# A change to a kernel

A Trainium2 kernel in Tile. Each change is traced through the code before it is run; then its result is given, and at the end why.

## The inputs

The reference program's inputs, by name, type and shape:

~~~text
x: float32 [1, 256, 512]
ctx_2048: float32 [1, 4096, 512]
L0_xattn_wq: float32 [512, 2048]
L0_xattn_wk: float32 [512, 512]
L0_xattn_wv: float32 [512, 512]
L0_xattn_wo: float32 [2048, 512]
L0_xattn_wk_ctx: float32 [512, 512]
L0_xattn_wv_ctx: float32 [512, 512]
L0_xattn_q_norm_w: float32 [128]
L0_xattn_k_norm_w: float32 [128]
L0_attn_W_in: float32 [2320, 512]
L0_attn_conv_w: float32 [1280, 4]
L0_attn_conv_b: float32 [1280]
L0_attn_dt_bias: float32 [16]
L0_attn_A_log: float32 [16]
L0_attn_D: float32 [16]
L0_attn_norm_weight: float32 [1024]
L0_attn_W_out: float32 [512, 1024]
L0_ffn_gate_w: float32 [512, 32]
L0_ffn_wg: float32 [32, 512, 192]
L0_ffn_wu: float32 [32, 512, 192]
L0_ffn_wd: float32 [32, 192, 512]
L0_ffn_sg: float32 [512, 384]
L0_ffn_su: float32 [512, 384]
L0_ffn_sd: float32 [384, 512]
~~~

## The kernel

This version passes the check below. Parts that the changes do not touch are left out, as marked.

~~~python
from contextlib import ExitStack
import numpy as np
import concourse.bass as bass
import concourse.tile as tile
from concourse import mybir
from concourse.ap import dram_disjoint_views
from concourse.masks import make_identity
from concourse._compat import with_exitstack
FP = mybir.dt.float32
U32 = mybir.dt.uint32
I32 = mybir.dt.int32
AF = mybir.ActivationFunctionType
# ... lines 13 to 15 left out
P = 128
L = 256
NT = L // P
DM = 512
KD = DM // P
T = 4096
CK = 512
NC = T // CK
NH = 16
NKV = 4
REP = NH // NKV
HD = 128
HALF = HD // 2
SCALE = 1.0 / float(np.sqrt(HD))
THETA = 10000.0
MASKED = -1.0e30
# ... lines 32 to 45 left out
REST = FE - P
NP = NE // 2
WGU = KD * 2 * FE
NHELD = 5
HEAD = 4
TAIL = 6
ROUNDS = L // P
def rope_tables():
    inv = (1.0 / np.float32(THETA) ** (np.arange(0, HD, 2, dtype=np.float32) / np.float32(HD))).astype(np.float32)
    freqs = np.outer(np.arange(L, dtype=np.float32), inv).astype(np.float32)
    return np.stack([np.cos(freqs), np.sin(freqs)], axis=1).astype(np.float32)
@with_exitstack
def perceiver_layer(ctx: ExitStack, tc: tile.TileContext, a: dict, out: bass.AP):
    nc = tc.nc
    V, S, G, TE = nc.vector, nc.scalar, nc.gpsimd, nc.tensor
# ... lines 61 to 75 stand in the diff
    V.tensor_tensor(nb[:, 0:1], nb[:, 0:1], nb[:, 1:2], ALU.mult)
    small_scores = const.tile([1, 1], I32, name="small_scores")
    V.tensor_scalar(small_scores, nb[:, 0:1], BOUND / float(np.sqrt(HD)), None, ALU.is_le)
    ident = const.tile([P, P], FP, name="ident")
    make_identity(nc, ident)
    ones = const.tile([P, P], FP, name="ones")
    G.memset(ones, 1.0)
    mhalf = const.tile([P, NH], FP, name="mhalf")
    G.memset(mhalf, -0.5)
    cmask = const.tile([P, P], FP, name="cmask")
    G.memset(cmask, 0.0)
    G.affine_select(out=cmask, in_=cmask, compare_op=ALU.is_ge, fill=MASKED, base=0,
                    pattern=[[-1, P]], channel_multiplier=1)
    upper = const.tile([P, P], FP, name="upper")
    G.memset(upper, 1.0)
    G.affine_select(out=upper, in_=upper, compare_op=ALU.is_ge, fill=0.0, base=0,
                    pattern=[[1, P]], channel_multiplier=-1)
# ... lines 93 to 104 stand in the diff
        kvp = ctx.enter_context(tc.tile_pool(name="kvp", bufs=2))
        keep = ctx.enter_context(tc.tile_pool(name="keep", bufs=1))
        xn = keep.tile([P, NT, DM], FP, name="xn")
        xT = keep.tile([P, KD, L], FP, name="xT")
        oacc = keep.tile([P, NT, NKV, REP * P], FP, name="oacc")
        lacc = keep.tile([P, NT, NKV, REP * P], FP, name="lacc")
        conv_w = keep.tile([P, XCT, CONV], FP, name="conv_w")
        conv_b = keep.tile([P, XCT], FP, name="conv_b")
        norm_w = keep.tile([P, DIT], FP, name="norm_w")
        dt_bias, a_log, d_bc, ea = (keep.tile([P, SH], FP, name=n) for n in ("dt_bias", "a_log", "d_bc", "ea"))
        i8 = keep.tile([P, NT, 8], U32, name="i8")
        row = keep.tile([P, NT, TOPK], U32, name="row")
        row_y = keep.tile([P, NT, TOPK], U32, name="row_y")
        most = keep.tile([1, 1], FP, name="most")
        crowded = keep.tile([1, 1], I32, name="crowded")
        def carve(tl, *shapes):
            dims = " ".join(f"d{i}" for i in range(len(tl.shape) - 1))
            tl = tl if len(tl.shape) == 2 else tl.rearrange(f"p {dims} -> p ({dims})")
            out, at = [], 0
            for shape in shapes:
                n = int(np.prod(shape))
                v = tl[:, at:at + n]
                at += n
                if len(shape) == 2:
                    v = v.rearrange("p (a b) -> p a b", b=shape[1])
                elif len(shape) == 3:
                    v = v.rearrange("p (a b c) -> p a b c", b=shape[1], c=shape[2])
                out.append(v)
            assert at <= tl.shape[1]
            return out
        def ring(views):
            state = [0]
            def take():
                state[0] += 1
                return views[(state[0] - 1) % len(views)]
            return take
        def wpiece(src, name):
            n = src.shape[1]
            w = wpool.tile([P, KD, 512], FP, tag="w", name=name)
            nc.sync.dma_start(w[:, :, :n], src.rearrange("(k p) n -> p k n", p=P))
            return w
        def power_half(dst, src, scale, eps, n):
            v = small.tile([P, NH], FP, tag="pv", name="pv")
            V.tensor_scalar(v[:, :n], src, scale, eps, ALU.mult, ALU.add)
            G.tensor_tensor(dst, v[:, :n], mhalf[:, :n], ALU.pow)
        def layernorm(t):
            st = small.tile([P, 6], FP, tag="bn", name="bn")
            V.bn_stats(st, x_sb[:, t, :])
            mv = small.tile([P, 2], FP, tag="mv", name="mv")
            V.bn_aggr(mv, st)
            rs = small.tile([P, 1], FP, tag="rs", name="rs")
            power_half(rs, mv[:, 1:2], 1.0, 1e-5, 1)
            V.tensor_scalar(xn[:, t, :], x_sb[:, t, :], mv[:, 0:1], rs, ALU.subtract, ALU.mult)
        def turn_xn(t, tp):
            for k in range(KD):
                TE.transpose(tp[:, k * P:(k + 1) * P], xn[:, t, k * P:(k + 1) * P], ident)
            V.tensor_copy(xT[:, :, t * P:(t + 1) * P], tp.rearrange("p (k n) -> p k n", k=KD))
        def project(ps, lhs, rhs_of):
            for k in range(KD):
                TE.matmul(ps, lhs(k), rhs_of(k), start=(k == 0), stop=(k == KD - 1))
        actx = ctx.enter_context(ExitStack())
        pool = lambda name, bufs, **kw: actx.enter_context(tc.tile_pool(name=name, bufs=bufs, **kw))
# ... lines 167 to 172 left out
        qT = qp.tile([P, NT, NH, P], FP, tag="qT", name="qT")
        aT = qT
        ctx_tiles = {0: ctx0}
        def load_ctx(c):
            ct = ctxp.tile([P, KD, CK], FP, tag="ctx", name="ctx")
            nc.sync.dma_start(ct, a["ctxT"][:, c * CK:(c + 1) * CK].rearrange("(k p) n -> p k n", p=P))
            ctx_tiles[c] = ct
        wk = wpiece(a["wk"], "wk")
        wq = [wpiece(a["wq"][:, 0:512], "wq0")]
        wv = wpiece(a["wv"], "wv")
        wq += [wpiece(a["wq"][:, j * 512:(j + 1) * 512], f"wq{j}") for j in range(1, 4)]
        load_ctx(1)
        def head_rms(raw, r):
            sq = krp.tile([P, REP, HD], FP, tag="sq", name="sq")
            G.tensor_tensor(sq, raw, raw, ALU.mult)
            ss = small.tile([P, REP], FP, tag="ss", name="ss")
# ... lines 189 to 195 stand in the diff
            kv[c + 1] = (kT, v)
            kns = {}
            def key_piece(i):
                ps = ps_mm.tile([P, 512], FP, tag="mm", name="ps_k")
                project(ps, lambda k: ct[:, k, i * P:(i + 1) * P], lambda k: wkc[:, k, :])
                raw = krp.tile([P, NKV, HD], FP, tag="kraw", name="kraw")
                S.copy(raw, ps.rearrange("p (h d) -> p h d", d=HD))
                r = small.tile([P, REP], FP, tag="r", name="r")
                head_rms(raw, r)
                kn = krp.tile([P, NKV, HD], FP, tag="kn", name="kn")
                G.tensor_tensor(kn, raw, r.unsqueeze(2).to_broadcast([P, NKV, HD]), ALU.mult)
                kns[i] = kn
            def key_transpose(i):
                tp = ps_tp.tile([P, NKV, P], FP, tag="tp", name="kTp")
                kn = kns.pop(i)
                for h in range(NKV):
                    TE.transpose(tp[:, h, :], kn[:, h, :], ident)
                S.activation(kT[:, :, i * P:(i + 1) * P], tp, AF.Copy, scale=kw_col)
# ... lines 214 to 258 stand in the diff
            o = norm_rope(ps.rearrange("p (h d) -> p h d", d=HD), t, tb)
            def turn():
                tp = ps_tp.tile([P, REP, P], FP, tag="tp", name="selfT")
                for h in range(REP):
                    TE.transpose(tp[:, h, :], o[:, h, :], ident)
                S.copy(dst, tp)
            return turn
# ... lines 266 to 290 stand in the diff
            e0, e1 = n * per, min((n + 1) * per, ROUNDS * NE)
            nc.sync.dma_start(xg[e0 * P:e1 * P, :].rearrange("(e p) d -> p e d", p=P),
                              xn[:, 0:1, :].to_broadcast([P, e1 - e0, DM]))
            if n == 0:
                for y in (ye, ye2):
                    nc.sync.dma_start(y[(NE - TAIL) * P:, :].rearrange("(e p) d -> p e d", p=P),
                                      xn[:, 0:1, :].to_broadcast([P, TAIL + 1, DM]))
        S.dma_start(conv_w, a["conv_w"])
        S.dma_start(conv_b, a["conv_b"])
        S.dma_start(norm_w, a["norm_weight"])
        for v, name in ((dt_bias, "dt_bias"), (a_log, "A_log"), (d_bc, "D")):
            S.dma_start(v, a[name].partition_broadcast(P))
        wo = [wpiece(a["wo"][j * 512:(j + 1) * 512, :], f"wo{j}") for j in range(4)]
        w_x0, w_x1 = (wpiece(a["W_inT"][:, c0:c0 + 512], f"w_in{c0}") for c0 in (1024, 1536))
        heads4 = lambda g: slice(g * REP, (g + 1) * REP)
        def keys_of(s, t):
            return t + 1 if s == 0 else CK // P
        def bounded_attention(beside):
            pp = pool("pp", 4)
            bq = small.tile([P, 3], FP, tag="bq", name="bq", bufs=1)
            V.tensor_reduce(bq[:, 0:1], qw_bc, AX.X, ALU.max, apply_absolute_value=True)
            V.tensor_reduce(bq[:, 1:2], kw_bc, AX.X, ALU.max, apply_absolute_value=True)
            shift = bq[:, 2:3]
            V.tensor_scalar(shift, bq[:, 0:1], bq[:, 1:2], -float(np.sqrt(HD)), ALU.mult, ALU.mult)
            V.tensor_scalar(shift, shift, BOUND, None, ALU.add)
            outs = {}
            def scores(s, g, t, i):
                kT, _ = kv[s]
                sc = ps_sc.tile([P, REP * P], FP, tag="sc", name="scT")
                TE.matmul(sc, kT[:, g, i * P:(i + 1) * P], qT[:, t, heads4(g), :].rearrange("p h q -> p (h q)"),
                          start=True, stop=True)
                pr = pp.tile([P, REP * P], FP, tag="pr", name="prT")
                S.activation(pr, sc, AF.Exp, bias=shift, scale=SCALE)
                if s == 0 and i == t:
                    p3 = pr.rearrange("p (h q) -> p h q", q=P)
                    V.tensor_tensor(p3, p3, upper.unsqueeze(1).to_broadcast([P, REP, P]), ALU.mult)
# ... lines 327 to 329 left out
                else:
                    V.tensor_tensor(la, la, pr, ALU.add)
                return pr
            def values(s, g, t, i, pr):
                _, v = kv[s]
                n = keys_of(s, t)
                if i == 0:
                    outs[g, t] = ps_o.tile([P, REP * P], FP, tag="o", name="oT")
                TE.matmul(outs[g, t], v[:, i, g * HD:(g + 1) * HD], pr, start=(i == 0), stop=(i == n - 1))
                if i == n - 1:
                    ov = oacc[:, t, g, :]
                    if s == 0:
                        V.tensor_copy(ov, outs.pop((g, t)))
                    else:
                        V.tensor_tensor(ov, outs.pop((g, t)), ov, ALU.add)
                    if s == NC:
                        ps = ps_sc.tile([P, REP * P], FP, tag="sc", name="ps_l")
                        TE.matmul(ps, ones, lacc[:, t, g, :], start=True, stop=True)
                        rl = lacc[:, t, g, :]
                        V.reciprocal(rl, ps)
                        V.tensor_tensor(aT[:, t, heads4(g), :].rearrange("p h q -> p (h q)"), ov, rl, ALU.mult)
            pending = []
            for s in range(NC + 1):
                if s < NC:
                    steps = [(s, g, t, i) for g in range(NKV) for t in range(NT) for i in range(keys_of(s, t))]
                else:
                    steps = [(s, g, t, i) for t in range(NT) for g in range(NKV) for i in range(keys_of(s, t))]
                extra = []
                if 0 < s < NC:
                    extra = context_steps(s)
                    if s + 1 < NC:
                        extra.append(lambda: load_ctx(s + 1))
# ... lines 362 to 367 stand in the diff
                    if s < NC:
                        while done < len(extra) * (n + 1) // len(steps):
                            extra[done]()
                            done += 1
                    elif n > len(steps) // NT + 1:
                        for f in beside():
                            f()
            for p in pending:
                values(*p)
        def general_attention():
            with ExitStack() as gctx:
                stp = gctx.enter_context(tc.tile_pool(name="gstp", bufs=2))
                ps_s2 = gctx.enter_context(tc.tile_pool(name="ps_s2", bufs=1, space=PSUM))
                room = carve(lacc, (2, CK), (2, CK), *[(CK // P, P)] * 3)
                take_pr, take_pt = ring(room[0:2]), ring(room[2:5])
# ... lines 383 to 388 stand in the diff
                            f()
                        clear(s - 1)
                        if s + 1 < NC:
                            load_ctx(s + 1)
                    kT, v = kv[s]
                    st = {k: stp.tile([P, NU], FP, tag=k, name=f"g{k}") for k in ("m", "neg", "l", "corr", "sum")}
                    stats[s] = st
                    for t in range(NT):
                        nk = keys_of(s, t)
                        width = nk * P
                        for hp in range(NH // 2):
                            i0 = t * NH + hp * 2
                            cols = slice(i0, i0 + 2)
                            g = hp * 2 // REP
                            sc = ps_s2.tile([P, 2, CK], FP, tag="sc2", name="sc")
                            for j in range(2):
                                TE.matmul(sc[:, j, :width], qT[:, t, hp * 2 + j, :], kT[:, g, :width],
                                          start=True, stop=True)
                            if s == 0:
                                V.tensor_tensor(sc[:, :, width - P:width], sc[:, :, width - P:width],
                                                cmask.unsqueeze(1).to_broadcast([P, 2, P]), ALU.add)
                                V.tensor_reduce(st["m"][:, cols], sc[:, :, :width], AX.X, ALU.max)
                            else:
                                mx = small.tile([P, 2], FP, tag="mx", name="mx")
                                V.tensor_reduce(mx, sc[:, :, :width], AX.X, ALU.max)
                                V.tensor_tensor(st["m"][:, cols], stats[s - 1]["m"][:, cols], mx, ALU.max)
                            V.tensor_scalar(st["neg"][:, cols], st["m"][:, cols], -SCALE, None, ALU.mult)
# ... lines 416 to 420 left out
                            if s > 0:
                                d = small.tile([P, 2], FP, tag="d", name="d")
                                V.tensor_tensor(d, stats[s - 1]["m"][:, cols], st["m"][:, cols], ALU.subtract)
                                S.activation(st["corr"][:, cols], d, AF.Exp, scale=SCALE)
                            pts = []
                            for j in range(2):
                                tp = ps_tp.tile([P, CK // P, P], FP, tag="tp", name="pT")
# ... lines 428 to 430 left out
                                (V.tensor_copy if j == 0 else S.copy)(pt[:, :nk, :], tp[:, :nk, :])
                                pts.append(pt)
                            pv = ps_mm.tile([P, 2, HD], FP, tag="mm", name="pv")
                            for j in range(2):
                                for i in range(nk):
                                    TE.matmul(pv[:, j, :], pts[j][:, i, :], v[:, i, g * HD:(g + 1) * HD],
# ... lines 437 to 439 left out
                            else:
                                for j in range(2):
                                    oj = o_sb[:, t, hp * 2 + j, :]
                                    V.scalar_tensor_tensor(oj, oj, st["corr"][:, i0 + j:i0 + j + 1], pv[:, j, :],
                                                           ALU.mult, ALU.add)
                    if s == 0:
                        V.tensor_copy(st["l"], st["sum"])
                    else:
                        V.tensor_tensor(st["l"], stats[s - 1]["l"], st["corr"], ALU.mult)
                        V.tensor_tensor(st["l"], st["l"], st["sum"], ALU.add)
                rl = stp.tile([P, NU], FP, tag="corr", name="grl")
                V.reciprocal(rl, stats[NC]["l"])
                for t in range(NT):
                    for hq in range(NH // 4):
                        i0 = t * NH + hq * 4
                        ov = o_sb[:, t, hq * 4:hq * 4 + 4, :]
                        V.tensor_tensor(ov, ov, rl[:, i0:i0 + 4].unsqueeze(2).to_broadcast([P, 4, HD]), ALU.mult)
# ... lines 457 to 459 left out
                        S.copy(aT[:, t, hq * 4:hq * 4 + 4, :], tp)
        ps_o = pool("ps_oT", 2, space=PSUM) if bounded else None
        m = {}
        banks = ring([(ps_mm, "mm")])
# ... lines 464 to 466 left out
        def mamba_memory():
            m["lm"], = carve(ctxp.tile([P, KD, CK], FP, tag="ctx", name="lm"), (SH, P))
            m["w_bcd"] = ctxp.tile([P, KD, CK], FP, tag="ctx", name="w_bcd")
            nc.sync.dma_start(m["w_bcd"][:, :, 0:272], a["W_inT"][:, 2048:2320].rearrange("(k p) n -> p k n", p=P))
            m["ru"] = ring([krp.tile([P, REP, HD], FP, tag="sq", name="ru") for _ in range(2)])
            off = [krp.tile([P, REP, HD], FP, tag="kn", name="off") for _ in range(2)]
            m["off"] = ring([o.rearrange("p h d -> p (h d)") for o in off])
            gu = krp.tile([P, REP, HD], FP, tag="kraw", name="gu")
            m["sh"] = krp.tile([P, REP, HD], FP, tag="kraw", name="sh").rearrange("p h d -> p (h d)")
            for t, (tag, shape) in enumerate((("kT", [P, NKV, CK]), ("v", [P, CK // P, NKV * HD]))):
                tl = kvp.tile(shape, FP, tag=tag, name=f"xc{t}")
                names = ("vdt", "nab", "u", "z", "z2", "ser", "dt", "dA", "acs", "tot", "decay", "e1")
                m["xc", t], *sm = carve(tl, (XCT, P), *[(SH,)] * len(names))
                m.update({(n, t): v for n, v in zip(names, sm)})
                m["gu", t] = gu[:, t, :]
                m["kv", t] = tl
            m["xraw"], = carve(lacc[:, 0], (XCT, P + CONV - 1))
            m["zs"] = wvc.rearrange("p (t k) n -> p t (k n)", t=NT)
            m["xt"] = wkc.rearrange("p (t k) n -> p t (k n)", t=NT)
            m["xdt"] = ctx0.rearrange("p (t k) n -> p t (k n)", t=NT)
            m["xdd"], m["s0"], m["y", 0], m["yT", 0] = carve(qT, (DI,), (DI,), (DI,), (DIT, P))
            m["y", 1], m["yT", 1] = carve(qT, (DI,), (DIT, P))
            G.memset(m["xraw"][:, :, 0:CONV - 1], 0.0)
            S.activation(ea, a_log, AF.Exp)
        heads = lambda ap: ap.rearrange("p (h e) -> p h e", e=SP)
        tok = lambda t: slice(t * P, (t + 1) * P)
        def project_out(t):
            def piece(j):
                if j == 0:
                    m["ps_o", t] = bank("ps_o")
                for h in range(4 * j, 4 * j + 4):
                    TE.matmul(m["ps_o", t], aT[:, t, h, :], wo[j][:, h % 4, :], start=(h == 0), stop=(h == NH - 1))
                if j == 3:
                    V.tensor_tensor(x_sb[:, t, :], m["ps_o", t], x_sb[:, t, :], ALU.add)
                    layernorm(t)
            return [lambda j=j: piece(j) for j in range(4)]
        def steps_of(t):
            vdt, nab, u, z, z2, ser, dt, dA, acs = (m[n, t] for n in ("vdt", "nab", "u", "z", "z2", "ser", "dt", "dA", "acs"))
            def product():
# ... lines 506 to 508 left out
                V.tensor_tensor(vdt, ps[:, 0:SH], dt_bias, ALU.add)
# ... lines 510 to 512 left out
            def series():
                V.tensor_scalar(z, u, 2.0, None, ALU.add)
# ... lines 515 to 518 left out
                for d in (13, 11, 9, 7, 5, 3):
                    V.scalar_tensor_tensor(ser, ser, 1.0 / d, z2, ALU.add, ALU.mult)
                V.scalar_tensor_tensor(ser, ser, 1.0, z, ALU.add, ALU.mult)
                V.tensor_scalar(vdt, vdt, 0.0, None, ALU.max)
                V.scalar_tensor_tensor(dt, ser, 2.0, vdt, ALU.mult, ALU.add)
                V.scalar_tensor_tensor(dA, dt, -1.0, ea, ALU.mult, ALU.mult)
            def sums():
# ... lines 526 to 530 left out
                if t == 0:
                    V.tensor_tensor(m["decay", 0], ps[:, SH:2 * SH], acs, ALU.subtract)
# ... lines 533 to 536 left out
        def decays(t):
            def piece(q):
                ru = m["ru"]()
                dA = m["dA", t]
                G.tensor_tensor(ru, upper.unsqueeze(1).to_broadcast([P, 4, P]),
                                dA[:, q * 4:q * 4 + 4].unsqueeze(2).to_broadcast([P, 4, P]), ALU.mult)
# ... lines 543 to 545 left out
                for h in range(4):
                    hh = q * 4 + h
                    V.tensor_scalar(lm[:, hh, :], pb[:, h * P:(h + 1) * P], m["acs", t][:, hh:hh + 1], 0.0,
                                    ALU.subtract, ALU.min)
                S.activation(lm[:, q * 4:q * 4 + 4, :], lm[:, q * 4:q * 4 + 4, :], AF.Exp)
            return [lambda q=q: piece(q) for q in range(4)]
        def channels(t):
            xc, xraw = m["xc", t], m["xraw"]
            def piece(ct):
                w, c0 = ((w_x0, ct * P) if ct < 4 else (w_x1, (ct - 4) * P) if ct < 8 else (m["w_bcd"], (ct - 8) * P))
                ps = bank("ps_xbc")[:, 0:P]
                project(ps, lambda k: w[:, k, c0:c0 + P], lambda k: xT[:, k, tok(t)])
                xb = xraw[:, ct, :]
                y = xc[:, ct, :]
                S.copy(xb[:, CONV - 1:], ps)
                S.activation(y, ps, AF.Identity, bias=conv_b[:, ct:ct + 1], scale=conv_w[:, ct, CONV - 1:CONV])
                for j in range(CONV - 1):
                    w = conv_w[:, ct, j:j + 1]
                    if ct % 4 == 3:
                        tap = small.tile([P, P], FP, tag="tap", name="tap", bufs=3)
                        S.activation(tap, xb[:, j:j + P], AF.Copy, scale=w)
                        G.tensor_tensor(y, y, tap, ALU.add)
                    else:
                        V.scalar_tensor_tensor(y, xb[:, j:j + P], w, y, ALU.mult, ALU.add)
            def active():
                S.activation(xc, xc, AF.Silu)
                if t + 1 < NT:
                    G.tensor_copy(xraw[:, :, 0:CONV - 1], xraw[:, :, P:P + CONV - 1])
            return [lambda ct=ct: piece(ct) for ct in range(XCT)], active
        def gates(t):
            def piece(j):
                ps = bank("ps_z")
                project(ps, lambda k: xT[:, k, tok(t)], lambda k: w_z[j][:, k, :])
                S.activation(m["zs"][:, t, j * 512:(j + 1) * 512], ps, AF.Silu)
            return [lambda j=j: piece(j) for j in range(2)]
        def tokens_back(t):
            xc, xt, xdt = m["xc", t], m["xt"][:, t, :], m["xdt"][:, t, :]
            def piece(q):
# ... lines 584 to 586 left out
                cols = slice(q * 512, (q + 1) * 512)
                S.copy(xt[:, cols], tp)
                V.tensor_tensor(heads(xdt[:, cols]), heads(xt[:, cols]),
                                m["dt", t][:, q * 8:q * 8 + 8].unsqueeze(2).to_broadcast([P, 8, SP]), ALU.mult)
            return [lambda q=q: piece(q) for q in range(2)]
        def mixing(t):
            def piece():
# ... lines 594 to 596 left out
                for q in range(4):
                    lq = m["lm"][:, q * 4:q * 4 + 4, :]
                    (V if q % 2 else G).tensor_tensor(lq, lq, m["gu", t].unsqueeze(1).to_broadcast([P, 4, P]), ALU.mult)
            return piece
        def within(t):
            def piece(j):
                m["py", t, j] = py = ps_o.tile([P, REP * P], FP, tag="o", name="ps_yd")
# ... lines 604 to 607 left out
        def state():
# ... lines 609 to 612 left out
            for j in range(2):
                cols = slice(j * 512, (j + 1) * 512)
                G.tensor_tensor(heads(m["xdd"][:, cols]), heads(m["xdt"][:, 0, cols]),
                                m["decay", 0][:, j * 8:j * 8 + 8].unsqueeze(2).to_broadcast([P, 8, SP]), ALU.mult)
                ps = bank("ps_s0")
                TE.matmul(ps, b0, m["xdd"][:, cols], start=True, stop=True)
                S.copy(m["s0"][:, cols], ps)
        def carried(t):
            def piece(j):
                cols = slice(j * 512, (j + 1) * 512)
                po = bank("ps_off")
                TE.matmul(po, m["xc", t][:, XCT - 1, :], m["s0"][:, cols], start=True, stop=True)
                m["off", t, j] = off = m["off"]()
                V.tensor_tensor(heads(off), heads(po),
                                m["e1", t][:, j * 8:j * 8 + 8].unsqueeze(2).to_broadcast([P, 8, SP]), ALU.mult)
            return [lambda j=j: piece(j) for j in range(2)]
        def assemble(t):
            y, zs = m["y", t], m["zs"][:, t, :]
            for j in range(2):
                cols = slice(j * 512, (j + 1) * 512)
                G.tensor_tensor(heads(y[:, cols]), heads(m["xt"][:, t, cols]),
                                d_bc[:, j * 8:j * 8 + 8].unsqueeze(2).to_broadcast([P, 8, SP]), ALU.mult)
                if t > 0:
                    G.tensor_tensor(y[:, cols], y[:, cols], m["off", t, j], ALU.add)
            for j in range(2):
                cols = slice(j * 512, (j + 1) * 512)
                V.tensor_tensor(y[:, cols], m["py", t, j], y[:, cols], ALU.add)
                V.tensor_tensor(y[:, cols], y[:, cols], zs[:, cols], ALU.mult)
            ss = small.tile([P, 1], FP, tag="ssy", name="ssy")
            S.activation(m["xdt"][:, t, :], y, AF.Square, accum_out=ss)
            m["ry", t] = ry = small.tile([P, 1], FP, tag="ry", name="ry")
            power_half(ry, ss, 1.0 / DI, 1e-5, 1)
        def turn_y(t):
            y, yT = m["y", t], m["yT", t]
            for q in range(2):
# ... lines 648 to 650 left out
                V.tensor_tensor(yT[:, q * 4:q * 4 + 4, :], tp.rearrange("p (i n) -> p i n", n=P),
                                norm_w[:, q * 4:q * 4 + 4].unsqueeze(2).to_broadcast([P, 4, P]), ALU.mult)
        def mamba_out(t):
# ... lines 654 to 656 left out
            V.scalar_tensor_tensor(x_sb[:, t, :], ps, m["ry", t], x_sb[:, t, :], ALU.mult, ALU.add)
            layernorm(t)
        def routing_memory():
            r = carve(lacc[:, 1], (P,), (P,), (NE,), (NT, NE), (NT, NE), (NT, NE), (NT, NE), (NT, NE), (NT, 8), (NT, 8),
                      (NT, TOPK), (NT, TOPK), (NT,), (NT * TOPK, NE), (FT, L))
            names = ("iota", "before", "first", "gate", "ev", "mask", "rank", "dst", "m8", "idx", "rowf", "w8", "den", "hot", "act")
            m.update(zip(names, r))
            m["hot"] = m["hot"].rearrange("p (t k) e -> p t k e", t=NT)
            G.iota(m["iota"], pattern=[[1, P]], base=0, channel_multiplier=0, allow_small_or_imprecise_dtypes=True)
            V.tensor_scalar(m["first"], m["iota"][:, 0:NE], float(P), None, ALU.mult)
            V.tensor_tensor(m["before"], upper, ident, ALU.subtract)
        def route(t):
# ... lines 669 to 674 left out
            V.tensor_tensor(ev, ev, sc, ALU.add)
            S.activation(sc, sc, AF.Exp)
            S.activation(ev, ev, AF.Exp)
            V.tensor_scalar(ev, ev, 1.0, None, ALU.add)
# ... lines 679 to 683 left out
            V.tensor_tensor(m["hot"][:, t], m["iota"][:, 0:NE].unsqueeze(1).to_broadcast([P, TOPK, NE]),
                            m["idx"][:, t, 0:TOPK].unsqueeze(2).to_broadcast([P, TOPK, NE]), ALU.is_equal)
            V.tensor_reduce(m["mask"][:, t, :], m["hot"][:, t].rearrange("p k e -> p e k"), AX.X, ALU.add)
        def scatter(t):
            for k in range(TOPK):
                G.indirect_dma_start(
                    out=xg_rows[t * TOPK + k], in_=xn[:, t, :], in_offset=None,
                    out_offset=bass.IndirectOffsetOnAxis(ap=row[:, t, k:k + 1], axis=0))
        def rows_of(t):
# ... lines 693 to 698 left out
            V.tensor_scalar(dst, rank, float(P), float((NE - 1) * P), ALU.is_ge, ALU.mult)
            V.tensor_tensor(dst, dst, rank, ALU.add)
            V.tensor_tensor(dst, dst, m["first"], ALU.add)
            V.tensor_tensor(hot, hot, dst.unsqueeze(1).to_broadcast([P, TOPK, NE]), ALU.mult)
            V.tensor_reduce(m["rowf"][:, t, :], hot, AX.X, ALU.add)
# ... lines 704 to 708 left out
        def shares():
# ... lines 710 to 714 left out
            V.tensor_reduce(m["den"], m["m8"][:, :, 0:TOPK], AX.X, ALU.add)
            V.tensor_scalar(m["den"], m["den"], 1e-20, None, ALU.add)
            V.reciprocal(m["den"], m["den"])
            V.tensor_tensor(m["w8"], m["m8"][:, :, 0:TOPK], m["den"].unsqueeze(2).to_broadcast([P, NT, TOPK]), ALU.mult)
        def shared_hidden(t):
# ... lines 720 to 726 left out
            def turn():
                tp = bank("ps_sh")[:, 0:FSH].rearrange("p (j n) -> p j n", n=P)
                for j in range(FT):
                    TE.transpose(tp[:, j, :], m["sh"][:, j * P:(j + 1) * P], ident)
                S.copy(m["act"][:, :, tok(t)], tp)
            return product, turn
        def shared_down(t):
# ... lines 734 to 736 left out
            V.tensor_tensor(x_sb[:, t, :], ps, x_sb[:, t, :], ALU.add)
# ... lines 738 to 742 left out
        def load_into(*tiles):
            for tl in tiles:
                slots.append(carve(tl, (WGU,))[0])
                load_piece(len(slots) - 1)
        run = lambda fs: [f() for f in fs]
# ... lines 748 to 759 left out
        if bounded:
            bounded_attention(beside)
            banks = ring([(ps_mm, "mm"), (ps_sc, "sc"), (ps_mm, "mm"), (ps_sc, "sc"), (ps_tp, "tp"), (ps_sc, "sc")])
# ... lines 763 to 765 left out
        for fs in plan:
            run(fs)
        out1 = project_out(1)
        product, series, sums = steps_of(1)
        chans, silu = zip(*(channels(t) for t in range(NT)))
# ... lines 771 to 779 left out
        sgu, = carve(oacc, (KD, 2, FSH))
        nc.sync.dma_start(sgu, a["sgu"].rearrange("(k p) b n -> p k b n", p=P))
        sd, gw = carve(kv[NC][0], (FT, DM), (KD, NE))
# ... lines 783 to 812 left out
        product, turn = shared_hidden(0)
# ... lines 814 to 816 left out
        load_into(wvc, wkc, ctx0)
        load_into(*w_out)
        pick, = carve(m["kv", 1], (NT * HEAD, P))
        pick = pick.rearrange("p (t e) r -> p t e r", t=NT)
        picked, = carve(m["kv", 0], (KD, HEAD, P))
        turn()
        shared_down(0)
        route(1)
        product, turn = shared_hidden(1)
# ... lines 826 to 831 left out
        turn()
        shared_down(1)
        actx.close()
        def gather(src, rows, t, *rings):
            got = []
            for k in range(TOPK):
                pool, tag = rings[k % len(rings)]
                yk = pool.tile([P, DM], FP, tag=tag, name="yk")
                G.indirect_dma_start(out=yk, out_offset=None, in_=src,
                                     in_offset=bass.IndirectOffsetOnAxis(ap=rows[:, t, k:k + 1], axis=0))
                got.append(yk)
            return got
        def add(got, t):
            for k, yk in enumerate(got):
                V.scalar_tensor_tensor(x_sb[:, t, :], yk, m["w8"][:, t, k:k + 1], x_sb[:, t, :], ALU.mult, ALU.add)
        class Rounds:
            def __init__(self, ctx, weights):
                pool = lambda name, bufs, **kw: ctx.enter_context(tc.tile_pool(name=name, bufs=bufs, **kw))
# ... lines 850 to 859 left out
            def turn(self, n):
                for i in range(2):
                    tp = self.ps_x.tile([P, KD, P], FP, tag="x", name="xgTp")
                    src = self.rows.pop((n, i))
                    for k in range(KD):
                        TE.transpose(tp[:, k, :], src[:, k * P:(k + 1) * P], ident)
                    self.xgT[n, i] = self.e4.tile([P, KD, P], FP, tag="xgT", name="xgT")
                    V.tensor_copy(self.xgT[n, i], tp)
            def gate_up(self, n):
                hid = self.hid[n] = self.e2.tile([P, 2 * FE], FP, tag="hid", name="hid")
                for i in range(2):
                    ps = self.ps_gu.tile([P, 2 * FE], FP, tag="gu", name="ps_egu")
                    xT = self.xgT.pop((n, i))
                    w = self.weights[3 * n + i].rearrange("p (k n) -> p k n", k=KD)
# ... lines 874 to 879 left out
            def turn_hidden(self, n):
                tp = self.ps_t.tile([P, 3, P], FP, tag="t", name="hidTp")
                h = self.hid.pop(n)
# ... lines 883 to 885 left out
                S.copy(self.hidT[n], tp)
            def spread_hidden(self, n, by):
                h = self.hid.pop(n)
# ... lines 889 to 893 left out
                S.copy(hs[:, 0:2, :], whole)
                for i in range(2):
                    TE.matmul(rest[:, i, :], h[:, 2 * P:3 * P], by[i], start=True, stop=True)
                for i in range(2):
                    half = slice(i * REST, (i + 1) * REST)
                    V.tensor_copy(hs[half, 2, :], rest[half, i, :])
            def down_into(self, n, total, first, last):
                wd = self.weights[3 * n + 2].rearrange("p (j n) -> p j n", j=3)
                h = self.hidT.pop(n)
# ... lines 903 to 906 left out
            def down(self, n, to):
                wd = self.weights[3 * n + 2].rearrange("p (j n) -> p j n", j=3)
                h = self.hidT.pop(n)
# ... lines 910 to 912 left out
                for i in range(2):
                    half = slice(i * REST, (i + 1) * REST)
                    TE.matmul(ps[i], h[half, 2, :], wd[half, 2, :], start=False, stop=True)
                for i in range(2):
                    y = self.e4.tile([P, DM], FP, tag="y", name="y_sb")
                    S.copy(y, ps[i])
                    r0 = (2 * n + i) * P
                    nc.scalar.dma_start(to[r0:r0 + P, :], y)
        with ExitStack() as rctx:
            main = Rounds(rctx, slots_of)
            yp = rctx.enter_context(tc.tile_pool(name="yp", bufs=3))
            load_into(yp.tile([P, WGU], FP, tag="wp", name="wp", bufs=1), sgu[:, 0:2], sgu[:, 2:4], sd)
            for k in range(KD):
# ... lines 926 to 929 left out
                (S.copy if k % 2 else V.tensor_copy)(picked[:, k], ps.rearrange("p (e r) -> p e r", r=P))
# ... lines 931 to 933 left out
            V.tensor_scalar(idx[:, :, 0:TOPK], idx[:, :, 0:TOPK], float(NE - TAIL), float(NE * P), ALU.is_ge, ALU.mult)
            V.tensor_tensor(rowf, rowf, idx[:, :, 0:TOPK], ALU.add)
            V.tensor_scalar(rowf, rowf, float(NE * P), None, ALU.min)
            V.tensor_copy(row_y, rowf)
            spread, = carve(m["kv", 0], (TAIL, L))
            def weights_back():
                V.tensor_tensor(sc, sc, mask, ALU.mult)
                V.tensor_tensor(sc, sc, m["den"].unsqueeze(2).to_broadcast([P, NT, NE]), ALU.mult)
# ... lines 942 to 952 left out
            for n in range(NP):
# ... lines 954 to 956 left out
                if n == LAST + 1:
                    add(got, 0)
                    got = gather(ye, row_y, 1, r_y, r_x, r_y, r_x, r_x, r_k)
                if n == LAST + 2:
                    add(got, 1)
                if FIRST <= n + 2 < NP:
                    main.fetch(n + 2)
                if FIRST <= n + 1 < NP:
                    main.turn(n + 1)
# ... lines 966 to 984 left out
            def finish(t):
                V.tensor_tensor(x_sb[:, t, :], total[t], x_sb[:, t, :], ALU.add)
# ... lines 987 to 992 left out
            with arms.Else():
# ... lines 994 to 996 left out
                for n in range(NP):
# ... lines 998 to 1001 left out
                    main.turn(n)
# ... lines 1003 to 1005 left out
                rowf = small.tile([P, NT, TOPK], FP, tag="rf", name="again_rowf", bufs=1)
                row2f = small.tile([P, NT, TOPK], FP, tag="r2f", name="row2f", bufs=1)
                row2 = small.tile([P, NT, TOPK], U32, tag="r2", name="row2", bufs=1)
                V.tensor_copy(rowf, row)
                V.tensor_scalar(row2f, rowf, float(NE * P), float(2 * NE * P), ALU.is_lt, ALU.mult)
                V.tensor_tensor(row2f, row2f, rowf, ALU.add)
                V.tensor_scalar(row2f, row2f, float(-NE * P), float(NE * P), ALU.add, ALU.min)
                V.tensor_copy(row2, row2f)
                for t in range(NT):
                    add(gather(ye2, row2, t, (main.e4, "xg")), t)
# ... lines 1016 to 1023 left out
def expert_pairs(wg, wu, wd):
    gu = np.concatenate([wg, wu], axis=2).reshape(NP, 2, KD, P, 2 * FE).transpose(0, 1, 3, 2, 4)
# ... lines 1026 to 1028 left out
    down = np.concatenate([first, rest], axis=2)
    return np.ascontiguousarray(np.concatenate([gu.reshape(NP, 2, P, WGU), down.reshape(NP, 1, P, WGU)], axis=1))
def host_layout(i):
    c = np.ascontiguousarray
    f = {k: np.asarray(v) for k, v in i.items()}
    xa, ma, fa = "L0_xattn_", "L0_attn_", "L0_ffn_"
    d = {
        "x": c(f["x"][0]),
        "ctxT": c(f["ctx_2048"][0].T),
        "rope": rope_tables(),
        "W_inT": c(f[ma + "W_in"].T),
        "W_outT": c(f[ma + "W_out"].T),
        "conv_w": c(f[ma + "conv_w"].reshape(XCT, P, CONV).transpose(1, 0, 2)),
        "conv_b": c(f[ma + "conv_b"].reshape(XCT, P).T),
        "norm_weight": c(f[ma + "norm_weight"].reshape(DIT, P).T),
# ... lines 1044 to 1050 stand in the diff
def kernel(**inputs):
    import concourse.bacc as bacc
    from concourse.bass_utils import run_bass_kernel_spmd
    arrays = {f"in_{k}_dram": v for k, v in host_layout(inputs).items()}
    nc = bacc.Bacc("TRN2", target_bir_lowering=False, num_devices=1)
    aps = {k[3:-5]: nc.dram_tensor(k, v.shape, mybir.dt.from_np(v.dtype), kind="ExternalInput").ap()
           for k, v in arrays.items()}
    out = nc.dram_tensor("out_0_dram", (L, DM), FP, kind="ExternalOutput").ap()
    with tile.TileContext(nc) as tc:
        perceiver_layer(tc, aps, out)
    r = run_bass_kernel_spmd(nc, [arrays], core_ids=[0])
    return r.results[0]["out_0_dram"].reshape(1, L, DM)
~~~

## The check

Each version is built for the chip and then run in the instruction-level simulator with its race detector on. The run must end, and the outputs must be finite and agree with the reference within bounds. A version can fail by a data race, a semaphore race, a deadlock, NaN or inf, wrong values, a read of memory that it has not written, or a refusal by the build. The simulator fills memory that was never written with NaN and refuses most reads of bytes that still belong to an earlier tile. Tile gives a tile its slot at its first write; tiles of one tag take their slots in the order in which the code first writes them, while other ready work may be reordered; a deadlock over slots is found when the kernel is built. The race detector takes semaphore waits and drains, with what follows from them, as order. Queue order serves between TensorE's matmuls and transposes, except in the row-tile case below; on another engine it does not order a compute instruction's write after an earlier compute instruction's read, whatever the distance. It also counts as data races, when nothing orders them, two engines on one PSUM bank and 32-partition quadrant, reads included; two matmuls from different row tiles of one tiling mode into one bank and quadrant; and two Pool instructions in which different Q7 cores both read or both write the same 16 partitions, the cores being counted from each operand's start partition. A wait on an engine's compute instruction covers its earlier compute instructions. Most reads of SBUF or PSUM bytes last written under another tensor's name are refused, padding included.

## Change 1, to the kernel above

~~~diff
--- before.py
+++ after.py
@@ -61,15 +61,20 @@
     early = ctx.enter_context(tc.tile_pool(name="early", bufs=1))
     const = ctx.enter_context(tc.tile_pool(name="const", bufs=1))
     nw = const.tile([1, 2, HD], FP, name="nw")
-    S.dma_start(nw[:, 0, :], a["q_norm_w"].unsqueeze(0))
-    S.dma_start(nw[:, 1, :], a["k_norm_w"].unsqueeze(0))
+    S.dma_start(nw, a["norm_ws"].unsqueeze(0))
     x_sb = const.tile([P, NT, DM], FP, name="x_sb")
     wkc = early.tile([P, KD, 512], FP, name="wkc")
     wvc = early.tile([P, KD, 512], FP, name="wvc")
     ctx0 = early.tile([P, KD, CK], FP, name="ctx0")
+    def load_ctx0(i, n):
+        cols = slice(i * P, (i + n) * P)
+        nc.sync.dma_start(ctx0[:, :, cols], a["ctxT"][:, cols].rearrange("(k p) n -> p k n", p=P))
+    load_ctx0(0, 1)
+    for k in range(0, KD, 2):
+        nc.sync.dma_start(wkc[:, k:k + 2, :], a["wk_ctx"][k * P:(k + 2) * P, :].rearrange("(k p) n -> p k n", p=P))
+    load_ctx0(1, 1)
     nc.sync.dma_start(x_sb, a["x"].rearrange("(t p) d -> p t d", p=P))
-    nc.sync.dma_start(wkc, a["wk_ctx"].rearrange("(k p) n -> p k n", p=P))
-    nc.sync.dma_start(ctx0, a["ctxT"][:, 0:CK].rearrange("(k p) n -> p k n", p=P))
+    load_ctx0(2, 2)
     nc.sync.dma_start(wvc, a["wv_ctx"].rearrange("(k p) n -> p k n", p=P))
     nb = const.tile([1, 2], FP, name="nb")
     V.tensor_reduce(nb, nw, AX.X, ALU.max, apply_absolute_value=True)
@@ -93,12 +98,11 @@
     xg = tc.dram_tile((ROUNDS * NE * P, DM), FP, name="xg")
     ye = tc.dram_tile(((NE + 1) * P, DM), FP, name="ye")
     ye2 = tc.dram_tile(((NE + 1) * P, DM), FP, name="ye2")
-    qw_bc = const.tile([P, HD], FP, name="qw_bc")
-    S.dma_start(qw_bc, a["q_norm_w"].partition_broadcast(P))
-    kw_bc = const.tile([P, HD], FP, name="kw_bc")
-    S.dma_start(kw_bc, a["k_norm_w"].partition_broadcast(P))
+    w_bc = const.tile([P, 2, HD], FP, name="w_bc")
+    S.dma_start(w_bc, a["norm_ws"].partition_broadcast(P))
+    qw_bc, kw_bc = w_bc[:, 0, :], w_bc[:, 1, :]
     kw_col = const.tile([P, 1], FP, name="kw_col")
-    S.dma_start(kw_col, a["k_norm_w"].unsqueeze(1))
+    S.dma_start(kw_col, a["norm_ws"][1, :].unsqueeze(1))
     def layer(ctx, bounded):
         small = ctx.enter_context(tc.tile_pool(name="small", bufs=4))
         wpool = ctx.enter_context(tc.tile_pool(name="wpool", bufs=6))
@@ -189,7 +193,7 @@
             V.tensor_reduce(ss, sq, AX.X, ALU.add)
             power_half(r, ss, 1.0 / HD, 1e-6, REP)
         kv = {}
-        def context_steps(c):
+        def context_pieces(c):
             ct = ctx_tiles.pop(c)
             kT = kvp.tile([P, NKV, CK], FP, tag="kT", name="kT")
             v = kvp.tile([P, CK // P, NKV * HD], FP, tag="v", name="v")
@@ -214,45 +218,44 @@
             def value_piece(i):
                 ps = ps_mm.tile([P, 512], FP, tag="mm", name="ps_v")
                 project(ps, lambda k: ct[:, k, i * P:(i + 1) * P], lambda k: wvc[:, k, :])
-                V.tensor_copy(v[:, i, :], ps)
-            steps = []
-            for i in range(CK // P):
-                steps += [lambda i=i: key_piece(i), lambda i=i: value_piece(i), lambda i=i: key_transpose(i)]
-            return steps
-        rope, tab_q, tab_k = carve(oacc, (NT, 2, HALF), (4, NT, HALF), (4, NT, HALF))
+                (S.copy if c == 0 else V.tensor_copy)(v[:, i, :], ps)
+            return [[lambda i=i, f=f: f(i) for i in range(CK // P)] for f in (key_piece, value_piece, key_transpose)]
+        def context_steps(c):
+            return [f for fs in zip(*context_pieces(c)) for f in fs]
+        rope, tab_q, tab_k = carve(oacc, (NT, 2, HALF), (2, NT, HD), (2, NT, HD))
         S.dma_start(rope, a["rope"].rearrange("(t p) c h -> p t c h", p=P))
         room = carve(lacc, *[(REP, HD)] * 8)
-        take_qn, take_ro, take_ru = ring(room[0:2]), ring(room[2:6]), ring(room[6:8])
-        for tb, w in ((tab_q, qw_bc), (tab_k, kw_bc)):
-            for i, (cs, half) in enumerate(((0, 0), (1, 1), (0, 1), (1, 0))):
-                wb = w[:, half * HALF:(half + 1) * HALF].unsqueeze(1).to_broadcast([P, NT, HALF])
-                G.tensor_tensor(tb[:, i], rope[:, :, cs, :], wb, ALU.mult)
+        take_ro, take_ru = ring(room[0:5]), ring(room[5:8])
+        def rope_table(tb, w):
+            half = lambda i: slice(i * HALF, (i + 1) * HALF)
+            wb = [w[:, half(i)].unsqueeze(1).to_broadcast([P, NT, HALF]) for i in range(2)]
+            for i in range(2):
+                V.tensor_tensor(tb[:, 0, :, half(i)], rope[:, :, 0, :], wb[i], ALU.mult)
+                V.scalar_tensor_tensor(tb[:, 1, :, half(i)], rope[:, :, 1, :], 2.0 * i - 1.0, wb[1 - i], ALU.mult, ALU.mult)
         def norm_rope(ps, t, tb):
             raw = krp.tile([P, REP, HD], FP, tag="kraw", name="raw")
             S.copy(raw, ps)
             r = small.tile([P, REP], FP, tag="r", name="r")
             head_rms(raw, r)
-            qn = take_qn()
-            V.tensor_tensor(qn, raw, r.unsqueeze(2).to_broadcast([P, REP, HD]), ALU.mult)
-            q1, q2 = qn[:, :, 0:HALF], qn[:, :, HALF:HD]
-            c1, s2, c2, s1 = (tb[:, i, t, :].unsqueeze(1).to_broadcast([P, REP, HALF]) for i in range(4))
+            cs, sn = (tb[:, i, t, :].unsqueeze(1).to_broadcast([P, REP, HD]) for i in range(2))
             o, u = take_ro(), take_ru()
-            V.tensor_tensor(o[:, :, 0:HALF], q1, c1, ALU.mult)
-            G.tensor_tensor(u[:, :, 0:HALF], q2, s2, ALU.mult)
-            V.tensor_tensor(o[:, :, HALF:HD], q2, c2, ALU.mult)
-            G.tensor_tensor(u[:, :, HALF:HD], q1, s1, ALU.mult)
-            V.tensor_tensor(o[:, :, 0:HALF], o[:, :, 0:HALF], u[:, :, 0:HALF], ALU.subtract)
-            V.tensor_tensor(o[:, :, HALF:HD], o[:, :, HALF:HD], u[:, :, HALF:HD], ALU.add)
+            V.tensor_tensor(o, raw, cs, ALU.mult)
+            V.tensor_tensor(u[:, :, 0:HALF], raw[:, :, HALF:HD], sn[:, :, 0:HALF], ALU.mult)
+            V.tensor_tensor(u[:, :, HALF:HD], raw[:, :, 0:HALF], sn[:, :, HALF:HD], ALU.mult)
+            V.tensor_tensor(o, o, u, ALU.add)
+            G.tensor_tensor(o, o, r.unsqueeze(2).to_broadcast([P, REP, HD]), ALU.mult)
             return o
         kT0 = kvp.tile([P, NKV, CK], FP, tag="kT", name="kT0")
         v0 = kvp.tile([P, CK // P, NKV * HD], FP, tag="v", name="v0")
         kv[0] = (kT0, v0)
-        extra = context_steps(0)
-        extra.pop(0)()
-        extra.pop(0)()
+        ctx_k, ctx_v, ctx_t = context_pieces(0)
+        for i in range(3):
+            ctx_k[i]()
         for t in range(NT):
             layernorm(t)
             turn_xn(t, ps_sc.tile([P, 512], FP, tag="sc", name="lnT"))
+        rope_table(tab_k, kw_bc)
+        rope_table(tab_q, qw_bc)
         def self_block(t, w, tb, dst):
             ps = ps_mm.tile([P, 512], FP, tag="mm", name="ps_self")
             project(ps, lambda k: xT[:, k, t * P:(t + 1) * P], lambda k: w[:, k, :])
@@ -266,25 +269,22 @@
         def self_value(t):
             ps = ps_mm.tile([P, 512], FP, tag="mm", name="ps_v0")
             project(ps, lambda k: xT[:, k, t * P:(t + 1) * P], lambda k: wv[:, k, :])
-            V.tensor_copy(v0[:, t, :], ps)
-        work = [lambda t=t: self_block(t, wk, tab_k, kT0[:, :, t * P:(t + 1) * P]) for t in range(NT)]
-        work += [lambda t=t: self_value(t) for t in range(NT)]
-        work += [lambda j=j, t=t: self_block(t, wq[j], tab_q, qT[:, t, REP * j:REP * (j + 1), :])
-                 for j in range(4) for t in range(NT)]
-        late = []
-        for f in work:
-            late.append(f())
-            if extra:
-                extra.pop(0)()
-            if len(late) > 2:
-                turn = late.pop(0)
+            S.copy(v0[:, t, :], ps)
+        k_of = lambda t: self_block(t, wk, tab_k, kT0[:, :, t * P:(t + 1) * P])
+        q_of = lambda j, t: self_block(t, wq[j], tab_q, qT[:, t, REP * j:REP * (j + 1), :])
+        q = [[lambda j=j, t=t: q_of(j, t) for t in range(NT)] for j in range(4)]
+        turns = ctx_t[0:3]
+        def last_key():
+            ctx_k[3]()
+            return ctx_t[3]
+        for f in (ctx_v[0], lambda: k_of(0), lambda: k_of(1), last_key, *q[0], ctx_v[1], lambda: self_value(0), *q[1],
+                  lambda: self_value(1), *q[2], ctx_v[2], *q[3], ctx_v[3]):
+            turns.append(f())
+            while len(turns) > 2:
+                turn = turns.pop(0)
                 if turn:
                     turn()
-        for f in extra:
-            f()
-        for turn in late:
-            if turn:
-                turn()
+        turns = [turn for turn in turns if turn]
         G.memset(xn[:, 0, :], 0.0)
         def clear(n):
             per = -(-ROUNDS * NE // (NC - 1))
@@ -362,6 +362,9 @@
                     extra.append(lambda: clear(s - 1))
                 done = 0
                 for n, st in enumerate(steps):
+                    if s == 0 and n == 3:
+                        for turn in turns:
+                            turn()
                     pending.append((*st, scores(*st)))
                     if len(pending) > 2:
                         values(*pending.pop(0))
@@ -383,6 +386,8 @@
                 o_sb = oacc.rearrange("p t g (h d) -> p t (g h) d", d=HD)
                 NU = NT * NH
                 stats = {}
+                for turn in turns:
+                    turn()
                 for s in range(NC + 1):
                     if 0 < s < NC:
                         for f in context_steps(s):
@@ -1044,7 +1049,8 @@
         "sgu": c(np.stack([f[fa + "sg"], f[fa + "su"]], axis=1)),
         "pairs": expert_pairs(f[fa + "wg"], f[fa + "wu"], f[fa + "wd"]),
     }
-    d.update({k: c(f[xa + k]) for k in ("wq", "wk", "wv", "wo", "wk_ctx", "wv_ctx", "q_norm_w", "k_norm_w")})
+    d.update({k: c(f[xa + k]) for k in ("wq", "wk", "wv", "wo", "wk_ctx", "wv_ctx")})
+    d["norm_ws"] = c(np.stack([f[xa + "q_norm_w"], f[xa + "k_norm_w"]]))
     d.update({k: c(f[ma + k]) for k in ("dt_bias", "A_log", "D")})
     d.update({k: c(f[fa + k]) for k in ("gate_w", "sd")})
     return d
~~~

### Trace

1. Inventory, in diff order.
   - Norm weights come from one DRAM array `norm_ws` into `nw`. `ctx0` and `wkc` load in pieces.
   - `w_bc` replaces two tiles; `kw_col` reads row 1.
   - `context_steps` splits into `context_pieces`. The copy of `v` is on ScalarE for c == 0.
   - The rope tables become two of `(2, NT, HD)` in `oacc`. The rings over `lacc` become `room[0:5]` and `room[5:8]`; `norm_rope` is rewritten.
   - Three key pieces run first (tags kraw, kn, mm). The tables are built after the layernorms.
   - The work loop has a new order, and what remains in `turns` is carried out of it.
   - Bounded attention runs `turns` at `s == 0 and n == 3`; general attention runs them before its loop.
   - The host builds `norm_ws`.

2. Norm weights. `np.stack` gives [2, 128]. `unsqueeze(0)` gives [1, 2, 128], the shape of `nw`. The partition broadcast gives [128, 2, 128], the shape of `w_bc`. Row 0 is q and row 1 is k, so `kw_col` takes k. `nb` reduces the last axis to [1, 2] as before. All bytes are written under their own names. Closed.

3. Are all columns of `ctx0` loaded? `load_ctx0(0,1)` covers 0:128, `(1,1)` covers 128:256 and `(2,2)` covers 256:512. For `wkc`, k = 0 and k = 2 cover blocks 0 to 3 and rows 0:512. Everything is covered once, into disjoint columns, and Tile supplies the completion waits.

4. Tables. Sizes in `oacc` are 2·2·64 = 256, then 2·2·128 = 512 twice, 1280 of 4096 elements. For i = 0, `tb[:,0]` low is cos·w1 and `tb[:,1]` low is −sin·w2. For i = 1, high is cos·w2 and +sin·w1. `norm_rope` forms x1·w1·cos − x2·w2·sin and x2·w2·cos + x1·w1·sin. Scaling by `r` last is the same algebra. The in-place add and multiply name exactly the same bytes on both sides. VectorE and GpSimd touch only SBUF here, all from partition 0. The first table read is after both `rope_table` calls. Closed.

5. Can three early key pieces stop on tag kn? The line with the buffer count of `krp` is left out; two slots are implied by `mamba_memory`. Suppose two. The write of kn for piece 2 needs the transposes of piece 0. Those transposes need only kn 0, `ident` and the first tp slot, and no result of piece 2. Other ready work can go ahead of the waiting write, so there is no cycle in the data. `kraw` 0 is freed by the write of kn 0. No deadlock is shown.

6. The work loop by hand. `turns` starts [T0, T1, T2].
   - ctx_v0 appends None; T0 and T1 run, leaving [T2, None].
   - k0: T2 runs, [None, k0]. k1: [k0, k1].
   - last_key: k0 runs, [k1, T3].
   - q00: k1 runs. q01: T3 runs, [q00, q01].
   - ctx_v1 and self_value(0) run q00 and q01, leaving two Nones. q10 and q11 leave [q10, q11].
   - self_value(1): q10 runs. q20: q11 runs. q21: [q20, q21].
   - ctx_v2: q20 runs. q30: q21 runs. q31: [q30, q31].
   - ctx_v3: q30 runs, [q31, None].
   
   The filter keeps exactly one closure, q31. All four context transposes have run, so `kT` of chunk 0 is whole.

7. Is `qT` ready when q31's heads are read? Its closure writes `qT[:, 1, 12:16]`. Chunk s = 0 has keys_of 1 and 2, so three steps per g; g = 3, t = 1 begins at n = 10. The closure runs at n = 3. That destination is safe.

8. Is the source of that closure still intact at n = 3? `o` comes from `take_ro()`. The ten calls are k0, k1, q00, q01, q10, q11, q20, q21, q30, q31. With five views, q31 is call 9 counted from 0, and 9 % 5 = 4, so `o` is `room[4]`. Each view is 4·128 = 512 elements, so `room[4]` is flat 2048:2560 of `lacc`. `lacc` is [P, 2, 4, 512], and offset 2048 is t = 1, g = 0.

9. Who writes `lacc[:, 1, 0, :]` before n = 3? The steps are n = 0 (g0, t0, i0), n = 1 (g0, t1, i0), n = 2 (g0, t1, i1), n = 3 (g1, t0, i0). The lines that define `la` and its first write are left out. The printed `else` does `V.tensor_tensor(la, la, pr, ALU.add)`, and the end reads the sums as `lacc[:, t, g, :]`, so `la` is that slice. At n = 2 an accumulation into t = 1, g = 0 has been issued. It overwrites `room[4]`, and `TE.transpose(tp[:, h, :], o[:, h, :], ident)` is issued only at n = 3. Tile keeps the order of the code: the transpose waits for these writes and reads probabilities. No race arises, since everything is ordered, but the data are wrong on every schedule of this path.

10. What do those values do? `pr` is exp(score·SCALE + shift), with shift = BOUND − sqrt(128)·max|qw|·max|kw|. The value of BOUND is left out. The branch is taken only where that product is at most BOUND; with norm weights near 1 the product is near 11.3, and any headroom is amplified exponentially. With BOUND at 20, `pr` is near e^8.7, about 6000. As a query against keys of size about 1, it gives scaled scores of standard deviation about 6000, far past 88, where fp32 exp overflows. Then `pr` and `la` hold inf, the reciprocal of the sum is 0, and inf·0 in the product with `ov` is NaN. Only a BOUND within about 3 of the product would keep the numbers finite and merely wrong.

11. General attention runs `turns` before its loop, and its carve of `lacc` is first written later, so that path keeps `room[4]`. Which path runs depends on the weights; weights near one select the bounded one.

12. Other moved pieces. `room[5:8]` serves `u`, consumed within its call. `S.copy` of `ps` into `v` and `v0` is a legal PSUM read. `G.memset(xn[:, 0, :], 0.0)` still follows every projection of `self_block` and `self_value`, and those read `xT`. No fault there.

13. Forecast: q31's rotated queries are destroyed by the softmax sums of g = 0, t = 1 before the deferred transpose. This is certain on the bounded path. It should show as inf out of the exponential and then NaN; finite wrong values are the second possibility.

Verdict before the run: it produces NaN or inf (chance of passing: 4 in 100).

### Result

The version produced NaN or inf.

~~~text
NonfiniteError: dt.float32@scT_718_set:[[512, 128], [1, 512]]_acted has 31674 nonfinite elements, 48.3306884765625%
~~~

## Trying a fix

Steps 8 to 10 found this fault. The tile `scT`, [128, 512], holds 65536 scores; 31674 nonfinite exponentials are the printed 48.33 %, likely its large positive scores. The last `take_ro` view must lie outside `lacc[:, 0, 0, :]` and `lacc[:, 1, 0, :]`; exchanging `room[4]` and `room[5]` keeps the deferral at `n == 3`.

~~~diff
--- before.py
+++ after.py
@@ -226,5 +226,5 @@
         S.dma_start(rope, a["rope"].rearrange("(t p) c h -> p t c h", p=P))
         room = carve(lacc, *[(REP, HD)] * 8)
-        take_ro, take_ru = ring(room[0:5]), ring(room[5:8])
+        take_ro, take_ru = ring(room[0:4] + room[5:6]), ring(room[4:5] + room[6:8])
         def rope_table(tb, w):
             half = lambda i: slice(i * HALF, (i + 1) * HALF)
~~~

The tenth `take_ro` call now returns `room[5]`, flat 2560:3072, which is t = 1, g = 1. Its sums begin at n = 4, after the closure's transposes at n = 3. `room[4]` now serves `u`, whose last read is issued before attention. Both rings keep their lengths and no space is added. General attention runs `turns` before it reuses `lacc`. The remaining risk is a second fault that the NaN stop hid. Chance of passing: 91 in 100.

The patched version passed the check.

The run confirms that exchanging the two views is enough; the patched version was not run on a chip. The patch cures the fault: the closure's source is no longer overwritten before its transposes read it, and the deferral to `n == 3` and the lengths of both rings stay. It gives up no part of the change. By the printed order, running the closure at `n == 1`, before that step's `scores`, would be another place to mend; it was not run. The tries leave open, as "likely", which scores overflowed.

## Why change 1 failed

The deciding rule comes from the code: storage must not be reused while a deferred read still needs it. Tile orders the accesses as written, so a chip would compute from the same overwritten data (not run). Before the change, these lines were protected because `for turn in late:` ran every remaining closure before any attention step.

The trace in hindsight. The forecast was right. Steps 6, 8 and 9 decided it, and they hold. The result settles the doubt of step 10, inf against finite wrong values: the nonfinite elements appear in the exponential itself. Step 9 rested on the left-out definition of `la`; the pass of the patched version, which moves only ring views, bears it out. Step 10 guessed BOUND and the norm weights, so "about 6000" and "within about 3" remain unconfirmed. Step 5 supposed the slot count of `krp`, and step 11 guessed which path the weights select.

To carry over. When a closure is deferred past a phase boundary, work out which ring view its source occupies and which later accumulator owns those bytes, then compare that accumulator's first write with the step that runs the closure.
